# A change to a kernel

A Trainium2 kernel in raw Bass. Each change is traced through the code before it is run; then its result is given, and at the end why.

## The inputs

From the reference program:

~~~python
kernel_name = 'mk_xattn_seq_d4_seqx_r4_0c6d8c'
~~~

The reference program's inputs, by name, type and shape:

~~~text
x: float32 [2, 1024, 256]
ctx_1024: float32 [2, 77, 256]
mask_1xS2_bf0: bool [1, 77]
L0_xattn_norm1_scale: float32 [256]
L0_xattn_norm2_scale: float32 [256]
L0_xattn_Wq: float32 [256, 256]
L0_xattn_bq: float32 [256]
L0_xattn_Wk: float32 [256, 256]
L0_xattn_bk: float32 [256]
L0_xattn_Wv: float32 [256, 256]
L0_xattn_bv: float32 [256]
L0_xattn_Wz: float32 [256, 256]
L0_xattn_bz: float32 [256]
L0_xattn_Wgz: float32 [256, 256]
L0_xattn_bgz: float32 [256]
L0_xattn_Wgh: float32 [256, 256]
L0_xattn_bgh: float32 [256]
L0_xattn_Wg1: float32 [256, 64]
L0_xattn_bg1: float32 [64]
L0_xattn_Wg2: float32 [64, 256]
L0_xattn_bg2: float32 [256]
L0_xattn_Wgc1: float32 [256, 64]
L0_xattn_bgc1: float32 [64]
L0_xattn_Wgc2: float32 [64, 256]
L0_xattn_bgc2: float32 [256]
L0_xattn_Awq: float32 [256, 256]
L0_xattn_abq: float32 [256]
L0_xattn_Awk: float32 [256, 256]
L0_xattn_abk: float32 [256]
L0_xattn_Awv: float32 [256, 256]
L0_xattn_abv: float32 [256]
L0_xattn_Awo: float32 [256, 256]
L0_xattn_abo: float32 [256]
L0_xattn_Wf1: float32 [256, 1024]
L0_xattn_bf1: float32 [1024]
L0_xattn_Wf2: float32 [1024, 256]
L0_xattn_bf2: float32 [256]
L1_xattn_norm1_w: float32 [256]
L1_xattn_norm1_b: float32 [256]
L1_xattn_norm2_w: float32 [256]
L1_xattn_norm2_b: float32 [256]
L1_xattn_norm3_w: float32 [256]
L1_xattn_norm3_b: float32 [256]
L1_xattn_gamma1: float32 [256]
L1_xattn_gamma2: float32 [256]
L1_xattn_fc1_w: float32 [4, 256]
L1_xattn_fc1_b: float32 [4]
L1_xattn_fc2_w: float32 [256, 4]
L1_xattn_fc2_b: float32 [256]
L2_xattn_Wq: float32 [256, 256]
L2_xattn_bq: float32 [256]
L2_xattn_Wk: float32 [256, 256]
L2_xattn_bk: float32 [256]
L2_xattn_Wv: float32 [256, 256]
L2_xattn_bv: float32 [256]
L2_xattn_Wo: float32 [256, 256]
L2_xattn_ln_gamma: float32 [256]
L2_xattn_ln_beta: float32 [256]
L3_xattn_m_norm_w: float32 [256]
L3_xattn_in_proj_w: float32 [256, 1288]
L3_xattn_conv_w: float32 [768, 4]
L3_xattn_conv_b: float32 [768]
L3_xattn_dt_bias: float32 [8]
L3_xattn_A_log: float32 [8]
L3_xattn_D_skip: float32 [8]
L3_xattn_gnorm_w: float32 [512]
L3_xattn_out_proj_w: float32 [512, 256]
L3_xattn_ca_ln_w: float32 [256]
L3_xattn_ca_ln_b: float32 [256]
L3_xattn_Wq: float32 [256, 256]
L3_xattn_Wk: float32 [256, 256]
L3_xattn_Wv: float32 [256, 256]
L3_xattn_Wo: float32 [256, 256]
~~~

## The kernel

This version passes the check below. Parts that the changes do not touch are left out, as marked.

~~~python
# ... lines 1 to 3 stand in the diff
from concourse import mybir
F32 = mybir.dt.float32
BF16 = mybir.dt.bfloat16
I32 = mybir.dt.int32
U8 = mybir.dt.uint8
ALU = mybir.AluOpType
ACT = mybir.ActivationFunctionType
AX = mybir.AxisListType
P = 128
B, S, D, M = 2, 1024, 256, 77
DC = D // P
T = 512
J = S // T
SUB = T // P
# ... lines 18 to 27 left out
    vec, at = {}, 0
# ... lines 29 to 51 left out
CONST = {"ident": (0, 128), "mean": (128, 256), "last": (256, 384),
         "future": (396, 524), "ones": (524, 652), "steep": (390, 391), "eps6": (652, 653), "eps5": (653, 654), "neg": (660, 661), "sel": (661, 665), "half": (665, 667), "head": (667, 675), "row": (675, 678), "same": (678, 806), "copy": (806, 934), "pick": (934, 938), "unit": (938, 942), "later": (942, 943), "first": (943, 944)}
NCONST = 944
NPARTS = 6
def constants():
# ... lines 57 to 60 left out
    put("ident", np.eye(P))
# ... lines 62 to 75 left out
    put("half", (p[:, None] // 16 % 2 == np.arange(2)) * 16 ** -0.5)
# ... lines 77 to 84 left out
    put("first", r < 12)
# ... lines 86 to 93 left out
def xattn_stack_kernel(nc, xT, ctxT, mask, maskc, vecs, m0, m1, m2, rows6, consts, outT):
    vcol, nvec, mats, sizes = layout()
    with ExitStack() as ctx:
# ... lines 97 to 99 left out
        SHARED = (
            (("count", 1), ("q3b_mm", 1), ("sel_mm", J)),
# ... lines 102 to 109 left out
            (("g", 8 * (SWEEPS_BF + SWEEPS_F + 1)), ("dme0", 8)),
            (("z", 4 * J), ("dme1", 8)),
            (("zg", 4 * J), ("ldt", 1), ("dtx0", 8)),
            (("okc", 4), ("dtx1", 8)),
            (("dd", 4), ("dm0", 8)),
# ... lines 115 to 132 stand in the diff
            (("b1_pn", B * J), ("x41", J)),
            (("d_ln", 2 * B), ("ef0", 2 * J)),
            (("d_r", 2 * B), ("ef1", 2 * J)),
            (("b1_ex", B * J), ("xs0", J)),
            (("b1_pt", B * J), ("xs1", J)),
# ... lines 138 to 141 left out
        before, home = {}, {}
# ... lines 143 to 148 left out
        for names in STARTED.values():
# ... lines 150 to 154 left out
        def sem(name):
            name = home.get(name, name)
            if name not in sems:
                sems[name] = ctx.enter_context(nc.semaphore(name))
            return sems[name]
        def after(name, n):
            return sem(name), n + before.get(name, 0)
        X = sb("X", [P, DC, B, S])
# ... lines 163 to 173 left out
        IR = sb("IR", [P, B * J, SUB])
# ... lines 175 to 177 left out
        ps = ctx.enter_context(nc.psum_tensor("ps", [P, 8, 512], F32))
        def cn(name, rows=P):
            return CN[0:rows, CONST[name][0]:CONST[name][1]]
# ... lines 181 to 249 left out
        MXP = [VB[:, b * 1024:b * 1024 + T].rearrange("p (s n) -> p s n", s=SUB) for b in range(B)]
# ... lines 251 to 256 left out
        KEPT = sb("KEPT", [P, DC * B * M + 2 * D + 2 * P + B * 32])
        NXS = KEPT[:, 0:DC * B * M].rearrange("p (c n) -> p c n", c=DC)
        ECA, ECB = (KEPT[:, DC * B * M + k * D:DC * B * M + (k + 1) * D] for k in range(2))
# ... lines 260 to 277 left out
        UTK = c4r.take(SUB, P)
        USR = c4r.take(B, S)
        YSR = c4r.take(B, S)
        MN = c4r.take(B, SUB * J)
        assert c4r.at <= lower
        PE1 = [PX[n][:, 0:8 * T] for n in range(2)]
# ... lines 284 to 296 stand in the diff
        PT1 = [a[0:M, 0, :] for a in XC1]
        c7 = Carver(0)
        XBW = XBC * (T + TAPS - 1)
        xb = [c7.take(XBW) for _ in range(B)]
# ... lines 301 to 326 left out
        XT, WX, SE, YT = ([xb[b][:, k:k + 512] for b in range(B)] for k in (1024, 1536, 2048, 2560))
        LAM, ETR, DTR, LR = (ef[0][:, k * T:(k + 1) * T] for k in range(4))
        WR, RR = (ef[1][:, k * T:(k + 1) * T] for k in range(2))
        WM, EEN = (VB[:, k * T:(k + 1) * T].rearrange("p (s n) -> p s n", s=SUB) for k in range(2))
# ... lines 331 to 346 left out
        class Chain:
# ... lines 348 to 357 left out
            def turn(self):
# ... lines 359 to 363 left out
        def mm(out, lhsT, rhs, first=True, last=True):
            return nc.tensor.matmul(out, lhsT, rhs, start=first, stop=last)
# ... lines 366 to 373 left out
        def bc(a, n, axis):
            a = a.unsqueeze(axis)
            shape = list(a.shape)
            shape[axis] = n
            return a.broadcast_to(shape)
# ... lines 379 to 384 left out
        def rows(q):
            return slice(32 * q, 32 * q + 32)
# ... lines 387 to 425 left out
        def norm_dve(dve, p, j, src, rt, out, mean, xc=None, sq=None, units=BS, at=bank, between=None, then=None):
            if mean:
                for b in units:
                    nc.vector.tensor_tensor(sq[b][:, 0, :], src(b)[:, 0], src(b)[:, 1], ALU.add).then_inc(sem("norm_sum"), 1)
                for b in units:
                    dve.wait_ge(*after("norm_mean", CENTRED[p] + n2(j, b)))
                    nc.vector.tensor_tensor(xc[b], src(b), bc(at(b, 0), DC, 1), ALU.subtract).then_inc(sem("norm_xc"), 1)
# ... lines 433 to 437 left out
            for b in units:
                dve.wait_ge(*after("norm_rt", NORMS[p] + n2(j, b)))
                nc.vector.tensor_tensor(out(b), xc[b] if mean else src(b), bc(rt[b], DC, 1), ALU.mult).then_inc(sem("norm_xn"), 1)
# ... lines 441 to 453 left out
        def prep_act(act, p):
            act.wait_ge(*after("kv_vp", LAYER[p] + 1))
            if PARTS[p] == 1:
                nc.scalar.activation(VS[:, 0, :, :].rearrange("m b n -> m (b n)"), ps[0:M, V_BANK[p], :], ACT.Copy).then_inc(sem("kv_vs"), 1)
                return
            act.wait_ge(*after("vz", 1))
            for k in range(2):
                half = slice(16 * k, 16 * k + 16)
# ... lines 462 to 464 left out
        def prep_dve(dve, p, bias):
            for g in range(2):
                keys = ps[:, K_BANK[p] + g, 0:B * M]
                dve.wait_ge(*after("kv_kp", 2 * LAYER[p] + g + 1))
                if p == "a3":
                    nc.vector.scalar_tensor_tensor(out=KF[:, 0, g, :, :], in0=keys.rearrange("p (b m) -> p b m", b=B), scalar=32 ** -0.5,
                                                   in1=bc(KEEP[:, :], B, 1), op0=ALU.mult, op1=ALU.mult).then_inc(sem("kv_kb"), 1)
                for k in range(PARTS[p]) if p != "a3" else ():
                    nc.vector.tensor_scalar(KF[:, k, g, :, :].rearrange("p b m -> p (b m)"), keys, v(bias, g),
                                            32 ** -0.5 if PARTS[p] == 1 else cn("half")[:, k:k + 1], ALU.add, ALU.mult).then_inc(sem("kv_kb"), 1)
# ... lines 475 to 511 left out
                    last = nc.tensor.transpose(bank(b, 0)[:, s * P:(s + 1) * P], MXP[b][:, s, :], cn("ident"))
# ... lines 513 to 563 left out
        def maxima_dve(dve, p, j, second=None):
            for i, (g, k) in enumerate(key_sets(p)):
                for b in BS:
# ... lines 567 to 570 left out
                    nc.vector.tensor_reduce(where[:, :, :, i] if PARTS[p] == 1 else where[:, :, 2 * k:2 * k + 2, 2 * g:2 * g + 2],
                                            ps[:, 4 * b:4 * b + 4, 0:HALF].rearrange("p r (s m) -> p r s m", m=M), AX.X, ALU.max, negate=True).then_inc(sem("att_mx"), 1)
# ... lines 573 to 597 left out
        def mamba_order():
            for j in range(J):
# ... lines 600 to 623 left out
                for s in range(SUB):
# ... lines 625 to 634 left out
        def xs(b, j):
            return X[:, :, b, tj(j)]
        @block.sync
        def _(sp):
# ... lines 639 to 654 left out
            with sp.Fori(0, J) as j:
                for b in BS:
                    sp.wait_ge(*after("y", n2(j, b)))
                    sp.dma_start(outT[:, :, b, tj(j)], X[:, :, b, tj(j)]).then_inc(sem("st"), 16)
            sp.wait_ge(*after("st", 16 * B * J))
        @block.gpsimd
        def _(pool):
            nc.gpsimd.dma_start(X[:, :, :, :].rearrange("p c b s -> p (c b s)"), xT).then_inc(sem("ld_x"), 16)
# ... lines 663 to 671 left out
            def shares(q):
                pool.wait_ge(*after("b1_ri", q + 1))
                pr = PR[q % B][q // B][:, 0:4, 0:M]
                nc.gpsimd.tensor_tensor(pr, pr, bc(RS[:, q % B, q // B, 0:4], M, 2), ALU.mult).then_inc(sem("b1_pn"), 1)
# ... lines 676 to 678 left out
            nc.gpsimd.memset(MX4.rearrange("p t n -> p (t n)"), 0.0).then_inc(sem("mz"), 1)
# ... lines 680 to 682 left out
            for k in range(2):
                nc.gpsimd.memset(ONE2[:, k, 16 * k:16 * k + 16], 1.0).then_inc(sem("oz"), 1)
            for q in UNITS[B:]:
                shares(q)
            for mo in range(DC):
# ... lines 688 to 694 stand in the diff
                nc.gpsimd.memset(STATE[b], 0.0).then_inc(sem("m0"), 1)
            h3 = lambda a: a.rearrange("p (h n) -> p h n", h=HM)
            for piece, b, j, s in mamba_order():
                if piece == "s1":
                    q = B * j + b
                    pool.wait_ge(*after(of("dtx", b), 4 * j + s + 1))
                    nc.gpsimd.tensor_tensor(h3(WX[b]), h3(XT[b]), bc(WM[:, s, 32 * q:32 * q + HM], PD, 2), ALU.mult).then_inc(sem(of("wx", b)), 1)
            for b in BS:
                pool.wait_ge(*after(of("y7", b), SUB * J))
            nc.gpsimd.memset(VB[:, 0:B * 1024], 0.0).then_inc(sem("mz"), 1)
        @block.tensor
        def _(pe):
            pe.wait_ge(*after("ld_cn", 16))
            def spare(to, n):
                mm(ps[:, to, 0:n], cn("ident"), CN[:, 0:n])
            for n in range(3):
                spare(0, T)
# ... lines 712 to 722 left out
            for c in range(DC):
                last = nc.tensor.transpose(ps[:, 6, c * P:(c + 1) * P], F6C[:, c * P:(c + 1) * P], cn("ident"))
            last.then_inc(sem("s_mm"), 1)
            pe.wait_ge(*after("e6", 1))
            for c in range(DC):
                last = nc.tensor.transpose(ps[:, 7, c * P:(c + 1) * P], E6[:, c * P:(c + 1) * P], cn("ident"))
# ... lines 729 to 733 left out
            for n in range(2):
                spare(3, T)
            wk_, wz = w("WkT", 2), w("WzT", 2)
            for j in range(J):
                for b in BS:
# ... lines 739 to 753 left out
                    for t, to in ((FT6, 6), (ET6, 7)):
                        for c in range(DC):
                            last = mm(ps[:, to, 0:P], t[:, c, :], t[:, c, :], c == 0, c == DC - 1)
# ... lines 757 to 783 left out
                for b in BS:
                    pe.wait_ge(*after("gg", n2(j, b)))
                    for k, (lo, mo, to) in enumerate(((0, 0, 3), (0, 1, 1), (64, 0, 0), (64, 1, 2))):
                        if k == 2:
                            pe.wait_ge(*after("zg", nk(j, 4, 2 * b + 1)))
                        mm(bank(b, to), WA[lo:lo + 64, mats["Wg2c"][1] + mo * P:mats["Wg2c"][1] + (mo + 1) * P], GG[b][lo:lo + 64, :]).then_inc(sem("gam_mm"), 1)
# ... lines 790 to 832 left out
            def counted():
                pe.wait_ge(*after("okc", 2 * B))
                mm(ps[0:1, 1, T - 8:T - 4], cn("ones")[:, 0:1], OKC[:, :]).then_inc(sem("count"), 1)
# ... lines 836 to 892 left out
            def scores1(q, at):
                b, span = part_of(q)
# ... lines 895 to 905 left out
                    last = nc.tensor.transpose(at[0:M, s * P:(s + 1) * P], PR[q % B][q // B][:, s, 0:M], cn("ident"))
                last.then_inc(sem("b1_tr"), 1)
            def mlp(j):
                items = MLP[j]
                for i in range(len(items) + 1):
                    for b in BS:
                        at = bank(b, i % 2)
                        if i >= 2 and i < len(items):
                            read = items[i - 2]
# ... lines 915 to 922 left out
                            else:
                                pe.wait_ge(*after("ff", nk(j, 16, 2 * read + b)))
# ... lines 925 to 964 left out
            for n in range(2):
                spare(0, T)
# ... lines 967 to 972 left out
            spare(3, T)
            spare(3, 256)
# ... lines 975 to 980 left out
            spare(3, 256)
# ... lines 982 to 984 left out
            spare(1, T)
            spare(1, T)
            spare(1, 192)
            for q in UNITS[B:]:
                turned1(q, bank1(q, 1))
            for q in UNITS:
                pe.wait_ge(*after("b1_pt", q + 1))
                last = mm(ps[rows(q), 0, :], NF[0:M, q % B, :], PT1[q])
# ... lines 993 to 1001 left out
            spare(2, 256)
            pe.wait_ge(*after("u5", 1))
            mm(ps[:, 3, :], G6, U5).then_inc(sem("wu_mm"), 1)
            spare(2, 448)
            pe.wait_ge(*after("wu", 1))
            mm(ps[:, 4, :], cn("same"), WU).then_inc(sem("var_mm"), 1)
            def linear(mo, to):
                for q in UNITS:
                    last = mm(ps[:, to + q, :], ECA[rows(q), mo * P:(mo + 1) * P], U5[rows(q)])
                last.then_inc(sem("e_mm"), 1)
            spare(2, 384)
            pe.wait_ge(*after("v_ln", 1))
            linear(0, 4)
            spare(2, 256)
            pe.wait_ge(*after("q3c", 1))
            pe.wait_ge(*after("u6", 1))
            for s in range(SUB):
                last = nc.tensor.transpose(ps[:, 1, s * P:(s + 1) * P], U6[:, s * P:(s + 1) * P], cn("ident"))
            last.then_inc(sem("ut_mm"), 1)
            spare(2, 448)
            pe.wait_ge(*after("ut", 1))
            for q in UNITS:
                mm(ps[:, q, :], cn("copy")[rows(q)], U6[rows(q)]).then_inc(sem("rep_mm"), 1)
            pe.wait_ge(*after("xev", 1))
# ... lines 1026 to 1062 stand in the diff
                    k = 4 * i + g
                    last = mm(ps[rows(g), KEEPS[n], :], UTK[:, g, 32 * (B * i + b):32 * (B * i + b) + 32], PE1[n % 2][:, k * T:(k + 1) * T], i == 0, i == 1)
                last.then_inc(sem("o6_mm"), 1)
            def den(n):
                pe.wait_ge(*after("o6c", n + 1))
                mm(ps[:, KEEPS[n], :], cn("row")[:, 1:2].broadcast_to([P, P]), O6[n]).then_inc(sem("den_mm"), 1)
            def output(n):
                pe.wait_ge(*after("oo", n + 1))
# ... lines 1071 to 1132 stand in the diff
            queries2(0, [0])
            den(3)
            pe.wait_ge(*after("x2", 6))
            queries2(0, [1])
            output(3)
            pe.wait_ge(*after("x2", 4 * B))
# ... lines 1139 to 1145 left out
            def first_squares(g):
                for b in BS:
# ... lines 1148 to 1150 left out
                    else:
                        pe.wait_ge(*after("ra_sqs", b + 1))
                        mm(bank(0, 2 + b), cn("mean"), SQA[b][:, 0, :]).then_inc(sem("ra_ms"), 1)
# ... lines 1154 to 1173 left out
            for piece, b, j, s in mamba_order():
# ... lines 1175 to 1177 left out
                if piece == "in":
# ... lines 1179 to 1181 left out
                    elif k == 0 and b == 0:
                        pe.wait_ge(*after("ra_xn", 1))
                    elif k == 0:
                        pe.wait_ge(*after("ra_xn", 2))
# ... lines 1186 to 1228 left out
                elif piece == "rows":
# ... lines 1230 to 1232 left out
                    pe.wait_ge(sem("rows"), 1)
                    pe.wait_ge(*after(of("iev", 1), 6))
                    for k in range(SUB):
                        last = nc.tensor.transpose(ps[:, 6, k * P:(k + 1) * P], LR[:, k * P:(k + 1) * P], cn("ident"))
# ... lines 1237 to 1239 left out
                        last = nc.tensor.transpose(ps[:, 5, k * P:(k + 1) * P], WR[:, k * P:(k + 1) * P], cn("ident"))
                    last.then_inc(sem("rows_mm"), 1)
                    pe.wait_ge(sem("ltm"), 1)
                    mm(ps[:, 7, :], cn("last"), RN[0]).then_inc(sem("een_mm"), 1)
                elif piece == "sel":
                    pe.wait_ge(sem("lparts"), 1)
                    pe.wait_ge(sem("ld_sel"), 16)
                    if j:
                        pe.wait_ge(*after(of("y7", 0), SUB * j))
# ... lines 1249 to 1295 left out
                        last = nc.tensor.transpose(bank(b, 0)[:, c * P:(c + 1) * P], CV[b][:, c, sub], cn("ident"))
                    last.then_inc(sem(of("xt_mm", b)), 1)
                    nc.tensor.transpose(bank(b, 1)[:, 0:P], CV[b][:, 4, sub], cn("ident"))
# ... lines 1299 to 1324 left out
                elif piece == "out":
                    pe.wait_ge(*after(of("y7", b), SUB * j + SUB))
# ... lines 1327 to 1373 left out
        def _(act):
            act.wait_ge(*after("ld_cn", 16))
            act.wait_ge(*after("ld_vec", 16))
            def squares1(q):
                b, span = part_of(q)
                nc.scalar.activation(SQR1[q], X[:, :, b, span], ACT.Square).then_inc(sem("norm_sq"), 1)
# ... lines 1380 to 1394 left out
            for t, k in ((FT6, 6), (ET6, 7)):
                act.wait_ge(*after("s_mm", k - 5))
                nc.scalar.activation(t, ps[:, k, 0:DC * P].rearrange("p (c n) -> p c n", c=DC), ACT.Copy).then_inc(sem("ft6"), 1)
# ... lines 1398 to 1400 left out
            nc.scalar.activation(GS, ps[:, 7, 0:P], ACT.Copy, scale=D ** -0.5).then_inc(sem("g6"), 1)
# ... lines 1402 to 1405 left out
            for j in range(J):
# ... lines 1407 to 1414 left out
                for b in BS:
                    act.wait_ge(*after("z", nk(j, 4, 2 * b + 1)))
                    nc.scalar.activation(Z16[:, :, b, tj(j)], Z[:, :, b, tj(j)], ACT.Copy).then_inc(sem("z16"), 1)
# ... lines 1418 to 1427 left out
                for b in BS:
                    for k, (dst, bias, to) in enumerate(((GB[b][:, 0], v("bg2", 0), 3), (GB[b][:, 1], v("bg2", 1), 1),
                                                         (SQ[b][:, 0], v("bgc2", 0), 0), (SQ[b][:, 1], v("bgc2", 1), 2))):
                        act.wait_ge(*after("gam_mm", nk(j, 8, 4 * b + k)))
                        nc.scalar.activation(dst, bank(b, to), ACT.Sigmoid, bias=bias).then_inc(sem("gam"), 1)
# ... lines 1433 to 1439 left out
            def gates(j, to=UG, between=None):
                for q in range(2 * B):
# ... lines 1442 to 1444 left out
                    for mo in range(DC):
                        act.wait_ge(*after("hm", nk(j, 8, 2 * q + mo)))
                        act.wait_ge(*after("h", nk(j, 8, 4 + 2 * q + mo)))
                        nc.scalar.activation(to[b][mo], bank(b, 2 * jj + mo), ACT.Sigmoid).then_inc(sem("g"), 1)
# ... lines 1449 to 1475 left out
            for n, (b, mo) in enumerate(AHEAD):
                act.wait_ge(*after("vx_mm", n + 1))
                act.wait_ge(*after("h", 8 * (SWEEPS_BF + SWEEPS_F + 1) + 6 + 2 * b))
                nc.scalar.activation(VX[b][:, mo, :], bank(b, mo), ACT.Copy).then_inc(sem("vx"), 1)
# ... lines 1480 to 1502 left out
            def weighted(q):
                b, span = part_of(q)
                act.wait_ge(*after("norm_xn", NORMS["l1"] + q + 1))
                for c in range(DC):
                    nc.scalar.activation(X[:, c, b, span], XC1[q][:, c, :], ACT.Identity, bias=v("l1b2", c), scale=v("l1w2", c)).then_inc(sem("f"), 1)
# ... lines 1508 to 1511 left out
            def turned1(q, at):
                act.wait_ge(*after("b1_tr", q + 1))
                nc.scalar.activation(PT1[q], at[0:M, :], ACT.Copy).then_inc(sem("b1_pt"), 1)
            def mlp(j):
                for i, item in enumerate(MLP[j]):
                    if item in ("square", "scores"):
                        nc.scalar.preload_act_table_set("natural_log_exp_and_others")
                    for b in BS:
# ... lines 1520 to 1526 left out
                        elif item == "turned":
# ... lines 1528 to 1546 left out
            for q in UNITS[B:]:
                b, span = part_of(q)
                act.wait_ge(*after("norm_xn", NORMS["l1"] + q + 1))
                nc.scalar.activation(X[:, 0, b, span], XC1[q][:, 0, :], ACT.Identity, bias=v("l1b2", 0), scale=v("l1w2", 0)).then_inc(sem("f"), 1)
# ... lines 1551 to 1555 left out
            act.wait_ge(*after("h4_mm", 1))
            nc.scalar.activation(U5, ps[:, 0, :], ACT.Gelu, bias=v("fc1b")).then_inc(sem("h4"), 1)
            nc.scalar.preload_act_table_set("natural_log_exp_and_others")
            nc.scalar.activation(cb("A"), v("alog"), ACT.Exp).then_inc(sem("expa"), 1)
            act.wait_ge(*after("var_mm", 1))
            nc.scalar.activation(VR, ps[:, 4, :], ACT.Ln, bias=cn("eps5")).then_inc(sem("v_ln"), 1)
            act.wait_ge(*after("v_ln", 1))
            nc.scalar.activation(VR, VR, ACT.Exp, scale=-0.5).then_inc(sem("v_r"), 1)
            def linear(mo):
                act.wait_ge(*after("e_mm", mo + 1))
                nc.scalar.activation(XE[mo], ps[:, 4:8, :].rearrange("p q n -> p (q n)"), ACT.Copy).then_inc(sem("xev"), 1)
            linear(0)
            act.wait_ge(*after("ut_mm", 1))
            nc.scalar.activation(UTK.rearrange("p s n -> p (s n)"), ps[:, 1, :], ACT.Copy).then_inc(sem("ut"), 1)
            for q in UNITS[:B]:
                b, span = part_of(q)
                act.wait_ge(*after("rep_mm", q + 1))
                nc.scalar.activation(USR[:, b, span], ps[:, q, :], ACT.Copy).then_inc(sem("us"), 1)
            for q in UNITS[B:]:
                b, span = part_of(q)
                act.wait_ge(*after("rep_mm", B * J + q + 1))
# ... lines 1577 to 1584 stand in the diff
                nc.scalar.activation(RD[n], ps[:, KEEPS[n], :], ACT.Ln).then_inc(sem("d_ln"), 1)
                act.wait_ge(*after("d_ln", n + 1))
                nc.scalar.activation(RD[n], RD[n], ACT.Exp, scale=-1.0).then_inc(sem("d_r"), 1)
            for n in range(2 * B):
                if n == 1:
# ... lines 1590 to 1598 stand in the diff
                for b in BS:
                    for mo in range(DC):
                        act.wait_ge(*after("q2_mm", nk(j, 4, 2 * b + mo)))
                        if j == 0 and b and mo:
                            act.wait_ge(*after("x2_mm", 4 * B))
                        nc.scalar.activation(QS[b][:, mo, :], bank(b, 2 * j + mo), ACT.Identity, bias=v("bq2", mo)).then_inc(sem("att_q"), 1)
            def first_roots(g, b):
                for u in BS:
# ... lines 1607 to 1612 left out
                    elif b == 0:
                        act.wait_ge(*after("ra_ms", u + 1))
# ... lines 1615 to 1625 left out
            for piece, b, j, s in mamba_order():
                n = 4 * j + s
                if piece == "in":
# ... lines 1629 to 1640 left out
                    nc.scalar.activation(XB[b][:, k, TAPS - 1:], inbank(b, j, k), ACT.Copy)
# ... lines 1642 to 1652 left out
                elif piece == "sq":
                    act.wait_ge(*after("x3", 4 * J))
                    for u in BS:
                        nc.scalar.activation(SQ7[u], X[:, :, u, T:2 * T], ACT.Square).then_inc(sem("norm_sq"), 1)
# ... lines 1657 to 1667 left out
                elif piece == "rows":
                    prep_act(act, "a3")
                    act.wait_ge(sem("rows_mm"), 1)
                    nc.scalar.activation(RN[0], ps[:, 6, :], ACT.Copy).then_inc(sem("ltm"), 1)
# ... lines 1672 to 1675 left out
                elif piece == "sel":
# ... lines 1677 to 1679 left out
                    nc.scalar.activation(AE[j], ps[:, 3, :], ACT.Identity, bias=cn("first"), scale=cn("later")).then_inc(sem("ab"), 1)
# ... lines 1681 to 1700 left out
                elif piece == "s1":
# ... lines 1702 to 1711 left out
                    nc.scalar.activation(XT[b], bank(b, 0), ACT.Copy).then_inc(sem(of("dtx", b)), 1)
                    act.wait_ge(*after(of("g7_mm", b), n + 1))
                    nc.scalar.activation(BT[b], bank(b, 1)[:, 0:P], ACT.Copy).then_inc(sem(of("bt", b)), 1)
# ... lines 1715 to 1719 left out
                elif piece == "out":
                    act.wait_ge(*after(of("y7", b), SUB * j + SUB))
# ... lines 1722 to 1748 left out
        def _(dve):
# ... lines 1750 to 1757 left out
            TT(CXC, CX[:, :, :], bc(ps[:, 4, 0:B * M], DC, 1), ALU.subtract).then_inc(sem("cn_xc"), 1)
# ... lines 1759 to 1761 left out
            def normed1(q):
                b, span = part_of(q)
                dve.wait_ge(*after("norm_rt", NORMS["r1"] + q + 1))
                TT(XN[:, :, b, span], X[:, :, b, span], bc(RTR1[q], DC, 1), ALU.mult).then_inc(sem("norm_xn"), 1)
# ... lines 1766 to 1845 left out
            def sweep(j, dst, gate=lambda q: UGB[q % B], opg=OPG, z=Z, aa=AAB, gz=GZB, between=None, last=False):
                for q in range(2 * B + 1):
                    if q == 2 and between:
                        between()
                    if q >= 1:
                        jj, b = (q - 1) // B, (q - 1) % B
                        span = slice(1, T + 1)
# ... lines 1853 to 1855 left out
                        half = slice(jj * T, (jj + 1) * T)
# ... lines 1857 to 1859 left out
                        for mo in range(DC):
                            first = dst[:, mo, b, 0, T * jj:T * jj + 1]
                            nc.vector.tensor_tensor_scan(dst[:, mo, b, jj, span], aa[b][:, mo, :], gz[b][:, mo, :],
                                                         first, ALU.mult, ALU.add).then_inc(sem("h"), 1)
# ... lines 1864 to 1877 left out
            def counted():
                dve.wait_ge(*after("count", 1))
# ... lines 1880 to 1905 left out
            def added0(j):
                for b in BS:
                    for mo in range(DC):
                        xd = X[:, mo, b, tj(j)]
# ... lines 1910 to 1916 left out
            def normed0(j):
                if j == 0:
                    dve.wait_ge(*after("wf1", 2))
                for b in BS:
                    dve.wait_ge(*after("norm_rt", NORMS["r2"] + n2(j, b)))
                    TT(XCM[j][b], xs(b, j), bc(RTB[b], DC, 1), ALU.mult).then_inc(sem("norm_xn"), 1)
            def mlp_added(j):
                for b in BS:
                    dve.wait_ge(*after("f2_mm", n2(j, b)))
                    for mo in range(DC):
                        xd = X[:, mo, b, tj(j)]
                        ins = STT(out=xd, in0=bank(b, 2 + mo), scalar=v("bf2", mo), in1=xd, op0=ALU.add, op1=ALU.add)
                    ins.then_inc(sem("x1"), 1)
            def weighted1(q):
                b, span = part_of(q)
                dve.wait_ge(*after("norm_xn", NORMS["l1"] + q + 1))
                TS(X[:, 1, b, span], XC1[q][:, 1, :], v("l1w2", 1), v("l1b2", 1), ALU.mult, ALU.add).then_inc(sem("fd"), 1)
            def context1(units, at, between=None, then=None):
                dve.wait_ge(*after("x1", units[-1] + 1))
                norm_dve(dve, "l1", 0, lambda q: X[:, :, part_of(q)[0], part_of(q)[1]], RT1, lambda q: XC1[q], True, XC1, SQ1, units, at("mean"), between, then)
                for q in units:
# ... lines 1938 to 1940 left out
                    ch.link(nc.vector.tensor_reduce(MX[:, b, k, 0:4], sc, AX.X, ALU.max, negate=True))
                    TT(PR[b][k][:, 0:4, 0:M], sc, bc(MX[:, b, k, 0:4], M, 2), ALU.add).then_inc(sem("b1_sh"), 1)
                for q in units:
                    dve.wait_ge(*after("b1_ex", q + 1))
                    b, k = q % B, q // B
                    ch.link(nc.vector.tensor_reduce(RS[:, b, k, 0:4], PR[b][k][:, 0:4, 0:M], AX.X, ALU.add))
                    nc.vector.reciprocal(RS[:, b, k, 0:4], RS[:, b, k, 0:4]).then_inc(sem("b1_ri"), 1)
            def ahead_added(*at):
                if at in ((), (0, 1)):
                    for n, (b, mo) in enumerate(AHEAD):
                        dve.wait_ge(*after("vx", n + 1))
                        xd = X[:, mo, b, tj(0)]
                        ins = TT(xd, xd, VX[b][:, mo, :], ALU.add)
# ... lines 1954 to 1965 left out
            TS(NEG3[:, :].rearrange("p (h m) -> p h m", h=4), bc(KEEP[:, :], 4, 1), cn("neg"), None, ALU.mult)
# ... lines 1967 to 1990 left out
            for q in UNITS[B:]:
                b, span = part_of(q)
                dve.wait_ge(*after("rep_mm", q + 1))
                nc.vector.tensor_copy(USR[:, b, span], ps[:, q, :]).then_inc(sem("us"), 1)
            for q in UNITS[:B]:
                b, span = part_of(q)
                dve.wait_ge(*after("rep_mm", B * J + q + 1))
                TS(YSR[:, b, span], ps[:, 4 + q, :], cn("row")[:, 2:3], None, ALU.add).then_inc(sem("ys"), 1)
            for c in range(4):
                TS(w("Wout", 4)[:, c, :], w("Wout", 4)[:, c, :], v("gnw", c), None, ALU.mult)
            def maxima(i, at):
                dve.wait_ge(*after("p1", i + 1))
                nc.vector.tensor_reduce(MN[:, 0, 2 * i:2 * i + 2], ps[:, at:at + 4, :].rearrange("p (t k) n -> p t (k n)", t=2), AX.X, ALU.max,
# ... lines 2004 to 2021 stand in the diff
            def scaled(n):
                dve.wait_ge(*after("d_r", n + 1))
                dve.wait_ge(*after("o6c", n + 1))
                TT(O6[n], O6[n], RD[n], ALU.mult).then_inc(sem("oo"), 1)
            def added(n):
                b, half = n // 2, n % 2
# ... lines 2028 to 2047 stand in the diff
            kept(2)
            added(1)
            scaled(2)
            added(2)
            kept(3)
            scaled(3)
            added(3)
            dve.wait_ge(*after("x2", 4 * B))
            dve.wait_ge(*after("mz", 3))
            def added2(j):
                for b in BS:
                    for mo in range(DC):
                        xd = X[:, mo, b, tj(j)]
                        dve.wait_ge(*after("o2_mm", nk(j, 4, 2 * b + mo)))
                        STT(out=xd, in0=bank(b, mo), scalar=cb("xb2", mo), in1=xd, op0=ALU.add, op1=ALU.add).then_inc(sem("o2"), 1)
                dve.wait_ge(*after("o2", nk(j, 4, 3)))
            def weighted2(j):
                for b in BS:
                    dve.wait_ge(*after("norm_xn", NORMS["x3"] + n2(j, b)))
                    for c in range(DC):
                        TS(X[:, c, b, tj(j)], XC[b][:, c, :], v("lg2", c), v("lb2", c), ALU.mult, ALU.add).then_inc(sem("x3"), 1)
# ... lines 2069 to 2072 left out
            def first_normed():
                for b in BS:
                    dve.wait_ge(*after("norm_rt", NORMS["x3"] + b + 1))
                    TT(XC[b], XC[b], bc(RT2[b], DC, 1), ALU.mult).then_inc(sem("norm_xn"), 1)
                weighted2(0)
                dve.wait_ge(*after("x3", 4))
                for b in BS:
                    ins = TT(SQA[b], X[:, :, b, 0:T], X[:, :, b, 0:T], ALU.mult)
# ... lines 2081 to 2089 left out
            for b in BS:
                TT(SQ2[b][:, 0, :], X[:, 0, b, tj(0)], X[:, 1, b, tj(0)], ALU.add).then_inc(sem("norm_sum"), 1)
            for b in BS:
                dve.wait_ge(*after("norm_mean", CENTRED["x3"] + b + 1))
                TT(XC[b], xs(b, 0), bc(bank(b, 0), DC, 1), ALU.subtract).then_inc(sem("norm_xc"), 1)
            attn_dve(dve, "a2", 1, first_sums, None, first_normed)
            for b in BS:
                dve.wait_ge(*after("ra_rt", b + 1))
                TT(XN3[b], X[:, :, b, 0:T], bc(RTA[b], DC, 1), ALU.mult).then_inc(sem("ra_xn"), 1)
# ... lines 2099 to 2101 left out
            TS(IDB, cn("ident"), 1.0, None, ALU.mult)
# ... lines 2103 to 2106 left out
            def conv(b, j, first):
                dve.wait_ge(*after(of("iev", b), 10 * j + first + 2))
                if first == 4 and j == 0:
# ... lines 2110 to 2118 left out
            def sums3(j):
                for u in BS:
                    TT(SQL[u][:, 0, :], X[:, 0, u, tj(j)], X[:, 1, u, tj(j)], ALU.add).then_inc(sem("norm_sum"), 1)
            def centred3(j):
                for u in BS:
                    dve.wait_ge(*after("norm_mean", CENTRED["l3"] + n2(j, u)))
                    TT(XL[u], xs(u, j), bc(bank(0, 2 + u), DC, 1), ALU.subtract).then_inc(sem("norm_xc"), 1)
# ... lines 2126 to 2132 left out
            def scaled3(j):
                for u in BS:
                    dve.wait_ge(*after("norm_rt", NORMS["l3"] + n2(j, u)))
                    TT(XL[u], XL[u], bc(RTL[u], DC, 1), ALU.mult).then_inc(sem("norm_xn"), 1)
# ... lines 2137 to 2146 left out
            for piece, b, j, s in mamba_order():
# ... lines 2148 to 2168 left out
                elif piece == "xq":
                    for u in BS:
                        dve.wait_ge(*after("norm_rt", NORMS["r3"] + u + 1))
                        TT(XN3[B + u], X[:, :, u, T:2 * T], bc(RT7[u], DC, 1), ALU.mult).then_inc(sem("norm_xn"), 1)
                elif piece == "dt":
# ... lines 2174 to 2184 left out
                    ins.then_inc(sem("rows"), 1)
                    dve.wait_ge(sem("rows"), 1)
# ... lines 2187 to 2190 left out
                    TT(WR.rearrange("p (s n) -> p s n", s=SUB), nls, lr[:, :, P - 1:P].broadcast_to([P, SUB, P]), ALU.add).then_inc(sem("led"), 1)
# ... lines 2192 to 2199 left out
                elif piece == "s2":
                    dve.wait_ge(*after(of("dme", b), n + 1))
                    TT(DM[b], DM[b], bc(bank(b, 1)[:, P:2 * P], HM, 1), ALU.mult).then_inc(sem(of("dm", b)), 1)
# ... lines 2203 to 2220 left out
                elif piece == "out":
# ... lines 2222 to 2228 left out
                    for mo in range(DC):
                        xd, t = X[:, mo, b, j * T:(j + 1) * T], (YT[b], SE[b])[mo]
# ... lines 2231 to 2234 left out
            def output3(j):
                for b in BS:
                    for mo in range(DC):
                        xd = X[:, mo, b, tj(j)]
# ... lines 2239 to 2325 left out
~~~

## The check

Each version is built for the chip and then run in the instruction-level simulator with its race detector on. The run must end, and the outputs must be finite and agree with the reference within bounds. A version can fail by a data race, a semaphore race, a deadlock, NaN or inf, wrong values, a read of memory that it has not written, or a refusal by the build. The simulator fills memory that was never written with NaN and refuses most reads of bytes that still belong to an earlier tile.

## Change 1, to the kernel above

~~~diff
--- before.py
+++ after.py
@@ -1,3 +1,4 @@
+import itertools
 from contextlib import ExitStack
 import numpy as np
 import concourse.bass as bass
@@ -115,18 +116,18 @@
             (("xr", B * J), ("dtr", 1), ("dm1", 8)),
             (("wf1", 2), ("wx0", 8)),
             (("ad", 4), ("iev0", 10 * J)),
-            (("p1", 12), ("g7_mm0", 8)),
+            (("p1", 14), ("g7_mm0", 8)),
             (("rep_mm", 8), ("ra_sqs", B), ("g7_mm1", 8)),
-            (("mn", 12), ("ra_ms", B), ("s70", 8)),
+            (("mn", 14), ("ra_ms", B), ("s70", 8)),
             (("us", 4), ("ra_ln", B), ("s71", 8)),
             (("ys", 4), ("ra_rt", B), ("yr0", 8)),
-            (("p2", 18), ("ra_xn", B), ("yr1", 8)),
-            (("mx4", B), ("y70", 8)),
-            (("mr_mm", B), ("y71", 8)),
+            (("p2", 20), ("ra_xn", B), ("yr1", 8)),
+            (("mx4", 2 * B), ("y70", 8)),
+            (("mr_mm", 2 * B), ("y71", 8)),
             (("o6c", 2 * B), ("cv0", 6 * J)),
             (("oo", 2 * B), ("cv1", 6 * J)),
-            (("um", B), ("wx1", 8)),
-            (("p2e", 18), ("iev1", 10 * J)),
+            (("um", 2 * B), ("wx1", 8)),
+            (("p2e", 20), ("iev1", 10 * J)),
             (("e_mm", 2), ("o6_mm", 4 * B), ("dm_mm0", 8)),
             (("den_mm", 2 * B), ("dm_mm1", 8)),
             (("b1_ri", B * J), ("x40", J)),
@@ -284,13 +285,9 @@
         XE = [PX[1][:, mo * 4 * T:(mo + 1) * 4 * T] for mo in range(DC)]
         O6 = [QS[n // 2][:, n % 2, :] for n in range(2 * B)]
         RD = [XC[n // 2][:, n % 2, :] for n in range(2 * B)]
-        TILES = {0: ((0, 2, 0), (2, 3, 2), (3, 5, 0), (5, 6, 2), (6, 8, 0)),
-                 1: ((0, 2, 0), (2, 3, 2), (3, 5, 0), (5, 6, 2), (6, 8, 0)),
-                 2: ((0, 2, 0), (2, 4, 4), (4, 6, 0), (6, 8, 4)),
-                 3: ((0, 2, 0), (2, 4, 4), (4, 6, 0), (6, 8, 4))}
-        DONE = (0, 5, 10, 14, 18)
+        TILES = ((0, 2, 0), (2, 3, 2), (3, 5, 0), (5, 6, 2), (6, 8, 0))
         KEEPS = (3, 3, 3, 7)
-        OUTS = (2, 6)
+        OUTS = ((4, 6), (4, 6), (4, 6), (2, 6))
         MX4 = VB[:, 0:J * SUB * P].rearrange("p (t n) -> p t n", n=P)
         XC1, SQ1 = XC + QS, ST + [PT[b][:, 0:2] for b in range(B)]
         RT1 = RTB + [PT[b][:, 2] for b in range(B)]
@@ -688,7 +685,7 @@
                 pool.wait_ge(*after("xev", mo + 1))
                 xd = X[:, mo, :, :].rearrange("p b (h t) -> p h b t", h=J)
                 nc.gpsimd.tensor_tensor(xd, xd, XE[mo].rearrange("p (h b t) -> p h b t", h=J, b=B), ALU.add).then_inc(sem("xe"), 1)
-            pool.wait_ge(*after("um", B))
+            pool.wait_ge(*after("um", 2 * B))
             nc.gpsimd.memset(VB[:, 0:B * 1024], 0.0).then_inc(sem("mz"), 1)
             pool.wait_ge(*after("x3", 4 * J))
             for b in BS:
@@ -1026,37 +1023,45 @@
             for q in UNITS:
                 mm(ps[:, 4 + q, :], GS[rows(q)], U6[rows(q)]).then_inc(sem("rep_mm"), 1)
             pe.wait_ge(*after("us", B * J))
-            spare(0, T)
-            spare(0, 256)
-            def maxima(i, to, times=1):
-                for g in tuple(range(4)) * times:
+            linear(1, 0)
+            turn = itertools.count()
+            def strip():
+                return rows(next(turn) % 4)
+            def maxima(i, to):
+                for g in range(4):
                     t, half = 2 * i + g // 2, g % 2
-                    last = mm(ps[:, to + g, :], USR[rows(g), 0, t * P:(t + 1) * P], YSR[rows(g), 0, half * T:(half + 1) * T])
+                    r = strip()
+                    last = mm(ps[:, to + g, :], USR[r, 0, t * P:(t + 1) * P], YSR[r, 0, half * T:(half + 1) * T])
                 last.then_inc(sem("p1"), 1)
-            def maxima1(t):
-                if t >= 2:
-                    pe.wait_ge(*after("mn", t + 3))
-                for half in range(2):
-                    g = 2 * (t % 2) + half
-                    last = mm(ps[:, 4 + g, :], USR[rows(g), 1, t * P:(t + 1) * P], YSR[rows(g), 1, half * T:(half + 1) * T])
+            def maxima1(t, times=1):
+                b, k = t // 8, t % 8
+                if t >= 6:
+                    pe.wait_ge(*after("mn", t - 3))
+                for n in range(2 * times):
+                    half, r = n % 2, strip()
+                    last = mm(ps[:, 4 + 2 * (t % 2) + half, :], USR[r, b, k * P:(k + 1) * P], YSR[r, b, half * T:(half + 1) * T])
                 last.then_inc(sem("p1"), 1)
-            def turned(b, to):
-                pe.wait_ge(*after("mx4", b + 1))
-                for t in range(SUB * J):
-                    last = nc.tensor.transpose(ps[:, to + t // 4, (t % 4) * P:(t % 4 + 1) * P], MX4[:, t, :], cn("ident"))
+            def turned(n):
+                pe.wait_ge(*after("mx4", n + 1))
+                if n:
+                    pe.wait_ge(*after("p2e", 5 * n - 1))
+                for t in range(SUB):
+                    last = nc.tensor.transpose(ps[:, 2 if n else 0, t * P:(t + 1) * P], MX4[:, 4 * (n % 2) + t, :], cn("ident"))
                 last.then_inc(sem("mr_mm"), 1)
-            def weights(n, m, read):
+            def weights(n, m):
                 b, half = n // 2, n % 2
-                first, past, to = TILES[n][m]
-                if read:
-                    pe.wait_ge(*after("p2e", read))
+                first, past, to = TILES[m]
+                if m < 2:
+                    pe.wait_ge(*after("um", n + 1))
+                if m != 1 and n + m:
+                    pe.wait_ge(*after("p2e", 5 * n + max(0, m - 1)))
                 for k in range(first, past):
-                    g = k % 4
-                    last = mm(ps[:, to + k - first, :], YSR[rows(g), b, k * P:(k + 1) * P], USR[rows(g), b, half * T:(half + 1) * T])
+                    r = strip()
+                    last = mm(ps[:, to + k - first, :], YSR[r, b, k * P:(k + 1) * P], USR[r, b, half * T:(half + 1) * T])
                 last.then_inc(sem("p2"), 1)
             def values(n, i):
                 b = n // 2
-                pe.wait_ge(*after("p2e", DONE[n + 1] if i else DONE[n] + (3 if n < 2 else 2)))
+                pe.wait_ge(*after("p2e", 5 * n + (5 if i else 3)))
                 if i == 0 and n in (1, 2):
                     pe.wait_ge(*after("d_ln", n))
                 for g in range(4):
@@ -1071,62 +1076,62 @@
                 for mo in range(DC):
                     if n:
                         pe.wait_ge(*after("x2", 2 * (n - 1) + mo + 1))
-                    mm(ps[:, OUTS[mo], :], ECB[:, mo * P:(mo + 1) * P], O6[n]).then_inc(sem("x2_mm"), 1)
+                    mm(ps[:, OUTS[n][mo], :], ECB[:, mo * P:(mo + 1) * P], O6[n]).then_inc(sem("x2_mm"), 1)
             def queries2(j, batches):
                 lin_pe(pe, "q2_mm", j, w("Wq2", 2), lambda b, c: X[:, c, b, tj(j)], (2 * j, 2 * j + 1), None, batches)
             pe.wait_ge(*after("ys", B * J))
             maxima(0, 4)
-            maxima(1, 0, 2)
+            pe.wait_ge(*after("xev", 2))
+            maxima(1, 0)
             pe.wait_ge(*after("mn", 1))
-            maxima(2, 4, 2)
-            pe.wait_ge(*after("mn", 2))
-            maxima(3, 0, 2)
-            pe.wait_ge(*after("mn", 3))
-            linear(1, 4)
-            pe.wait_ge(*after("mn", 4))
-            turned(0, 0)
-            pe.wait_ge(*after("xev", 2))
-            maxima1(0)
-            maxima1(1)
-            pe.wait_ge(*after("um", 1))
-            weights(0, 0, 0)
-            weights(0, 1, 0)
-            maxima1(2)
-            weights(0, 2, 1)
-            maxima1(3)
-            weights(0, 3, 2)
-            maxima1(4)
+            maxima1(4, 2)
+            maxima1(5, 2)
+            turned(0)
+            maxima1(6)
+            weights(0, 0)
+            weights(0, 1)
+            maxima1(7)
+            weights(0, 2)
+            maxima1(8)
+            weights(0, 3)
+            maxima1(9)
             values(0, 0)
-            weights(0, 4, 3)
-            maxima1(5)
-            weights(1, 0, 5)
-            weights(1, 1, 4)
-            maxima1(6)
+            weights(0, 4)
+            turned(1)
             values(0, 1)
-            weights(1, 2, 6)
-            maxima1(7)
+            maxima1(10)
+            weights(1, 0)
+            weights(1, 1)
+            maxima1(11)
+            weights(1, 2)
             den(0)
-            weights(1, 3, 7)
-            turned(1, 4)
+            maxima1(12)
+            weights(1, 3)
             values(1, 0)
-            weights(1, 4, 8)
+            maxima1(13)
+            weights(1, 4)
+            turned(2)
             values(1, 1)
-            pe.wait_ge(*after("um", 2))
-            weights(2, 0, 10)
-            weights(2, 1, 0)
+            maxima1(14)
+            weights(2, 0)
+            weights(2, 1)
+            maxima1(15)
+            weights(2, 2)
             den(1)
-            weights(2, 2, 11)
+            weights(2, 3)
+            values(2, 0)
+            weights(2, 4)
+            turned(3)
+            values(2, 1)
             output(0)
-            weights(2, 3, 12)
-            values(2, 0)
-            weights(3, 0, 13)
-            values(2, 1)
-            weights(3, 1, 14)
+            weights(3, 0)
+            weights(3, 1)
             output(1)
+            weights(3, 2)
             den(2)
-            weights(3, 2, 15)
-            weights(3, 3, 16)
+            weights(3, 3)
             values(3, 0)
+            weights(3, 4)
             output(2)
             values(3, 1)
             pe.wait_ge(*after("x2", 2))
@@ -1577,8 +1582,8 @@
                 nc.scalar.activation(YSR[:, b, span], ps[:, 4 + q, :], ACT.Identity, bias=cn("row")[:, 2:3]).then_inc(sem("ys"), 1)
             linear(1)
             def weights(n, m):
-                first, past, to = TILES[n][m]
-                act.wait_ge(*after("p2", DONE[n] + m + 1))
+                first, past, to = TILES[m]
+                act.wait_ge(*after("p2", 5 * n + m + 1))
                 nc.scalar.activation(PE1[n % 2][:, first * T:past * T], ps[:, to:to + past - first, :].rearrange("p k n -> p (k n)"), ACT.Exp).then_inc(sem("p2e"), 1)
             def den(n):
                 act.wait_ge(*after("den_mm", n + 1))
@@ -1590,9 +1595,9 @@
                     act.wait_ge(*after("xe", 2))
                 elif n:
                     act.wait_ge(*after("o6_mm", 2 * n - 2))
-                for m in range(len(TILES[n])):
+                for m in range(len(TILES)):
                     weights(n, m)
-                    if n and m == (2 if n == 1 else 1):
+                    if n and m == 2:
                         den(n - 1)
             den(3)
             def queries2(j):
@@ -2004,18 +2009,22 @@
                                         negate=True).then_inc(sem("mn"), 1)
             def maxima1(t):
                 at = 4 + 2 * (t % 2)
-                dve.wait_ge(*after("p1", t + 5))
-                nc.vector.tensor_reduce(MN[:, 1, t:t + 1], ps[:, at:at + 2, :].rearrange("p k n -> p (k n)"), AX.X, ALU.max, negate=True).then_inc(sem("mn"), 1)
-            def turned(b):
-                dve.wait_ge(*after("mn", 8 * b + 4))
-                if b == 0:
+                dve.wait_ge(*after("p1", t - 1))
+                nc.vector.tensor_reduce(MN[:, t // 8, t % 8:t % 8 + 1], ps[:, at:at + 2, :].rearrange("p k n -> p (k n)"), AX.X, ALU.max, negate=True).then_inc(sem("mn"), 1)
+            def turned(n):
+                b, half = n // 2, n % 2
+                dve.wait_ge(*after("mn", 4 * n + 2))
+                if n == 0:
                     dve.wait_ge(*after("mz", 2))
-                else:
-                    dve.wait_ge(*after("mr_mm", 1))
-                nc.vector.tensor_copy(MX4.rearrange("p t (g n) -> p t g n", g=4)[:, :, :, 6], bc(MN[:, b, :], 4, 2)).then_inc(sem("mx4"), 1)
-            def lowered(b, at):
-                dve.wait_ge(*after("mr_mm", b + 1))
-                TT(USR[:, b, :], USR[:, b, :], ps[:, at:at + 2, :].rearrange("p k n -> p (k n)"), ALU.add).then_inc(sem("um"), 1)
+                elif n > 1:
+                    dve.wait_ge(*after("mr_mm", n - 1))
+                nc.vector.tensor_copy(MX4[:, 4 * half:4 * half + 4].rearrange("p t (g n) -> p t g n", g=4)[:, :, :, 6],
+                                      bc(MN[:, b, 4 * half:4 * half + 4], 4, 2)).then_inc(sem("mx4"), 1)
+            def lowered(n):
+                b, half = n // 2, n % 2
+                dve.wait_ge(*after("mr_mm", n + 1))
+                span = USR[:, b, half * T:(half + 1) * T]
+                TT(span, span, ps[:, 2 if n else 0, :], ALU.add).then_inc(sem("um"), 1)
             def kept(n):
                 dve.wait_ge(*after("o6_mm", 2 * n + 2))
                 nc.vector.tensor_copy(O6[n], ps[:, KEEPS[n], :]).then_inc(sem("o6c"), 1)
@@ -2028,20 +2037,31 @@
                 for mo in range(DC):
                     xd = X[:, mo, b, half * T:(half + 1) * T]
                     dve.wait_ge(*after("x2_mm", 2 * n + mo + 1))
-                    TT(xd, ps[:, OUTS[mo], :], xd, ALU.add).then_inc(sem("x2"), 1)
-            for i in range(4):
-                maxima(i, 4 * (i % 2 == 0))
+                    TT(xd, ps[:, OUTS[n][mo], :], xd, ALU.add).then_inc(sem("x2"), 1)
+            maxima(0, 4)
+            maxima(1, 0)
             turned(0)
-            lowered(0, 0)
-            for t in range(6):
-                maxima1(t)
-            kept(0)
-            for t in range(6, 8):
+            maxima1(4)
+            lowered(0)
+            for t in range(5, 8):
                 maxima1(t)
             turned(1)
-            lowered(1, 4)
+            maxima1(8)
+            lowered(1)
+            maxima1(9)
+            kept(0)
+            maxima1(10)
+            maxima1(11)
+            turned(2)
+            maxima1(12)
+            lowered(2)
+            maxima1(13)
+            kept(1)
+            maxima1(14)
+            maxima1(15)
+            turned(3)
             scaled(0)
-            kept(1)
+            lowered(3)
             dve.wait_ge(*after("xe", 2))
             scaled(1)
             added(0)
~~~

### Trace

1. The hunks in order.
- `import itertools`.
- SHARED sizes: `p1`, `mn` 12→14; `p2`, `p2e` 18→20; `mx4`, `mr_mm`, `um` B→2B (4).
- `TILES` becomes one five-entry tuple, `DONE` is removed, and `OUTS` becomes per n (banks 4, 6; for n=3 banks 2, 6).
- gpsimd waits `um` 2B before clearing VB.
- PE helpers: two spares are replaced by `linear(1, 0)`. A rotating `strip()` is added, with new `maxima`, `maxima1`, `turned`, `weights` and `values`.
- PE order: `linear(1, 4)` and the `mn` waits go; `xev` 2 now stands between `maxima(0, 4)` and `maxima(1, 0)`.
- ACT: `weights` indexing, five tiles for each n, `den` after m=2.
- DVE: `maxima1`, `turned`, `lowered` work by halves, in a new order.

2. Semaphore totals. `p1`: `maxima` 0 and 1, then `maxima1` 4..15, gives 2+12=14. `mn` matches at 14. `p2` and `p2e` are 4·5=20. `mx4`, `mr_mm` and `um` have four each. All agree with SHARED.

3. `maxima1` handshake. DVE waits `p1` at t-1: t=4 needs 3, t=8 needs 7, t=15 needs 14, and these are exactly the counts after that product. PE at t≥6 waits `mn` t-3: t=6 needs 3, the increment for t=4, whose banks 4 and 5 it reuses. t=15 needs 12, the increment for t=13, banks 6 and 7. PE t=4 waits `mn` 1, after DVE has read banks 4..7. This closes.

4. `turned`. DVE n=0 waits `mn` 2 (columns 0..3 from two `maxima`). n=1 needs 6 (t=7), n=2 needs 10 (t=11), n=3 needs 14. MX4 halves alternate: n=2 waits `mr_mm` 1, n=3 waits `mr_mm` 2, each being the transpose that read that half. On PE, n=0 writes bank 0 after `mx4` 1, which follows `mn` 2, hence after the read of banks 0..3. For n≥1 it writes bank 2 and waits `p2e` 5n-1: 4, 9, 14, the m=3 tile that last used bank 2. Closed.

5. `lowered(n)` rewrites half of USR. Are older `maxima1` reads of that half finished? `lowered(2)` changes b=1, columns 0..511, read by t=8..11. PE issues all of these before `turned(2)`, matmuls complete in program order, and `mr_mm` 3 follows. `lowered(3)` comes after t=15 in the same way. `weights` at m<2 waits `um` n+1. Closed.

6. `weights` banks. m=0, n=1: waits `p2e` 5, the m=4 read of banks 0 and 1. m=1 uses bank 2, after `um`, which follows the transpose there. m=2 waits 5n+1, m=3 waits 5n+2, m=4 waits 5n+3. Each names the previous reader of its bank. PE1 has two halves; ACT's `o6_mm` 2n-2 wait covers n=2 and n=3. `strip()` picks any 32-row group of the replicas, with both operands on the same rows; different row tiles into one bank also deserve a look. Within `maxima1(4, 2)`, row strips differ for repeated writes to banks 4 and 5: strip k, k+1, k+2, k+3, so bank 4 is written from strips k and k+2. The printed earlier `maxima(..., 2)` rewrote a bank from the same strip. The Trainium skill's PSUM page says two writes from different row tiles to one bank must not overlap. Here a write to bank 5 stands between them, but both could still be in flight together. It is a possible hazard only, and whether the simulator models it is not shown.

7. Deadlock order. DVE `kept(0)` waits `o6_mm` 2, from `values(0, 1)`. PE reaches it after `turned(1)` (`mx4` 2, already issued by DVE) and `p2e` 5. PE's `maxima1(9)` precedes and DVE has consumed it. `kept(1)` stands before `maxima1(14)`; PE's `values(1, 1)` needs `mx4` 3 and `p2e` 10, neither depending on later DVE work. `den(1)` on ACT stands after `weights(2, 2)`, which PE issues before its `den(1)`; `values(2, 0)` waits `d_ln` 2, reachable. No cycle is found.

8. Outputs. `output(0)` writes banks 4 and 6 after `turned(3)`, which waits `mx4` 4 and so `mn` 14: t=14 and t=15 are read. `values(3, 0)` writes bank 7 later still. `output(3)` writes bank 2 after `p2e` 20 in `values(3, 1)`. Closed.

9. `linear(1, 0)`. PE's definition is `last = mm(ps[:, to + q, :], ECA..., U5...)`, so with `to`=0 the product for mo=1 lies in banks 0..3. The overwrite of banks 0..3 itself is safe: `us` B*J says the four copies of them are done. Who reads the product? ACT: `act.wait_ge(*after("e_mm", mo + 1))`, then `activation(XE[mo], ps[:, 4:8, :]...)`. That helper has no bank argument; no hunk touches it, and the ACT hunk keeps `linear(1)` as context. So ACT reads banks 4..7 for mo=1, while the product is in 0..3.

10. What orders that read against the new occupant of banks 4..7? PE after `linear(1, 0)` does `pe.wait_ge(*after("ys", B * J))`, then `maxima(0, 4)`, which writes banks 4, 5, 6, 7. `ys` reaches 4 when ACT's two YSR activations and DVE's two finish. ACT's `linear(1)` comes after its YSR activations, so `ys` says nothing of it. ACT needs only `e_mm` 2, which PE raised before `maxima(0, 4)`. PE's `xev` 2 wait stands after `maxima(0, 4)`. In the old order `mn` 3 and then `linear(1, 4)`, with `xev` 2 before `maxima1(0)`, enclosed the read.

11. Overlap in time: once the last `ys` arrives, PE streams four 512-column products into banks 4..7, while ACT reads 4·512 columns of the same banks, about 1.7 µs at one element a cycle. DVE's `maxima(0, 4)` also reads banks 4..7 after `p1` 1, with no wait on `xev`; the PSUM page counts even two engines' reads of one bank × quadrant as a collision. Nothing orders any of these pairs.

12. Values: XE[1] would also receive old GS·U6 products or maxima products in place of ECA·U5, and gpsimd adds XE[1] into X. So wrong values follow even without detection.

13. Weighing. The unordered PE write and ACT read of banks 4..7 holds on every schedule and is met before any output comparison. The wrong residual comes later. The row-strip question in step 6 is only possible. The forecast is a data race at `maxima(0, 4)` against ACT's `linear(1)`.

Verdict before the run: it fails with a data race (chance of passing: 3 in 100).

### Result

The version failed with a data race.

~~~text
PsumBankConflict: PSUM bank conflict (core 0): Activation READ(ps) and the earlier DVE READ(ps) both use PSUM bank 4, partitions 0-31, and nothing orders them: the earlier instruction is DVE instruction #290 and engine Activation is only synchronized with DVE instructions through #289.
Prior Instruction I-5017 : DVE TensorScalarPtr wait:S[rep_mm_ra_sqs_g7_mm1]>=5 out=[dt.float32@AR_set+4608:[[26640, 128], [1, 512]]] in=[dt.float32@ps_set+2048:[[4096, 128], [1, 512]], dt.float32@CN_set+677:[[944, 128], [1, 1]]] op0=AluOpType.add reverse0=False op1=AluOpType.bypass reverse1=False apply_transpose=False is_tensor_scalar_addr=False is_scalar_tensor_tensor=False is_tensor_tensor_scan=False negate_second_output=False  update:S[ys_ra_rt_yr0]++1
Current Instruction I-3667 : ACT Activation wait:S[e_mm_o6_mm_dm_mm0]>=2 out=[dt.float32@AR_set+16648:[[26640, 128], [1, 2048]]] in=[dt.float32@ps_set+2048:[[4096, 128], [1, 2048]], 0, 1, 0] func=ActivationFunctionType.Copy  update:S[xev]++1
~~~

## Trying a fix

Step 9 found the fault. The message's Activation read at `ps_set+2048`, 2048 columns, waiting for `e_mm` 2, is `linear(1)` on banks 4..7. Its reported partner is not `maxima(0, 4)` but DVE #290, the `YSR` read of bank 4 for q=0. ACT needs the product's bank.

~~~diff
--- before.py
+++ after.py
@@ -1567,7 +1567,7 @@
             act.wait_ge(*after("v_ln", 1))
             nc.scalar.activation(VR, VR, ACT.Exp, scale=-0.5).then_inc(sem("v_r"), 1)
-            def linear(mo):
+            def linear(mo, at=4):
                 act.wait_ge(*after("e_mm", mo + 1))
-                nc.scalar.activation(XE[mo], ps[:, 4:8, :].rearrange("p q n -> p (q n)"), ACT.Copy).then_inc(sem("xev"), 1)
+                nc.scalar.activation(XE[mo], ps[:, at:at + 4, :].rearrange("p q n -> p (q n)"), ACT.Copy).then_inc(sem("xev"), 1)
             linear(0)
             act.wait_ge(*after("ut_mm", 1))
@@ -1581,5 +1581,5 @@
                 act.wait_ge(*after("rep_mm", B * J + q + 1))
                 nc.scalar.activation(YSR[:, b, span], ps[:, 4 + q, :], ACT.Identity, bias=cn("row")[:, 2:3]).then_inc(sem("ys"), 1)
-            linear(1)
+            linear(1, 0)
             def weights(n, m):
                 first, past, to = TILES[m]
~~~

ACT now reads banks 0..3. `us` 4 precedes the product, `e_mm` 2 precedes this read, and `xev` 2 precedes `maxima(1, 0)`, so the bank's earlier and later users are ordered. `linear(0)` keeps bank 4, and no count or space changes. The remaining risk is the unsynchronised pair of row strips into each bank of `maxima1(4, 2)` and `maxima1(5, 2)`, or a fault hidden later. A pass is likely. Chance of passing: 85 in 100.

The patched version failed with a data race.

~~~text
PsumBankConflict: PSUM bank conflict (core 0): PE WRITE(ps) and the earlier PE WRITE(ps) both use PSUM bank 4, partitions 0-31, and nothing orders them: the earlier instruction is PE instruction #834 and engine PE is only synchronized with PE instructions through #829. PSUM collision: two Tensor Engine matmuls from different row tiles (stationary operands at SBUF partitions 0 and 64, tiling mode 32x128) write the same PSUM bank quadrant (partitions 0-127 and 0-127) without ordering. The PE array runs different row tiles of one tiling mode concurrently; on trn2 this is NRT error 1004 (PSUM_COLLISION) at 4 or more fp32 columns per matmul and silently wrong sums at 1-2 columns. Order the two with a semaphore wait, or put them on different banks. (neuron-cc's scheduler fences such pairs, in a pass concourse does not run; Tile serializes the accesses to each PSUM bank.)
[cut]
~~~

### A second try, on top of the first

The bank read of the first try is past: the run now reaches a fault which that one hid, the one step 6 suspected. PE #834 writes bank 4 and a later PE matmul writes it from another row tile, partitions 0 and 64. By the code, `maxima(0, 4)` and `maxima(1, 0)` take eight strips, so `maxima1(4, 2)` writes banks 4, 5, 4, 5 from strips 0, 1, 2, 3. Its `mn` 1 wait covers only `maxima(0, 4)`, consistent with #829; nothing separates the repeats. `maxima1(5, 2)` does the same in banks 6 and 7. The `strip()` call inside the repeat loop set this off. A repair can keep each bank on one strip through the repeats; a wait between them would spoil the back-to-back repeats. The message's tail is cut.

~~~diff
--- before.py
+++ after.py
@@ -1036,8 +1036,9 @@
             def maxima1(t, times=1):
                 b, k = t // 8, t % 8
+                strips = strip(), strip()
                 if t >= 6:
                     pe.wait_ge(*after("mn", t - 3))
                 for n in range(2 * times):
-                    half, r = n % 2, strip()
+                    half, r = n % 2, strips[n % 2]
                     last = mm(ps[:, 4 + 2 * (t % 2) + half, :], USR[r, b, k * P:(k + 1) * P], YSR[r, b, half * T:(half + 1) * T])
                 last.then_inc(sem("p1"), 1)
~~~

Repeats now use strips 0, 1 in banks 4, 5 and strips 2, 3 in banks 6, 7, so each bank stays on one row tile. The two calls take four strips fewer in all, which leaves the later rotation unchanged. Later `maxima1` calls wait for `mn`, and `weights` for `p2e` or `um`, before a bank changes strip. Semaphore counts stay. A fault further on remains possible, but none shows in the recount. Chance of passing: 86 in 100.

The patched version passed the check.

The pass confirms the two patches together: ACT's `linear(1)` reads banks 0 to 3, and each repeat in `maxima1` stays on one row strip per bank. It does not prove either patch alone, and the patched version was not run on a chip. This is a cure. It adds no wait and keeps the repeats and the new order; it gives up only the change of strip between repeats into one bank.

## Why change 1 failed

The first fault falls under the rule on the PSUM page: two engines may not touch one bank and quadrant unordered, reads included. Before the change, `linear(1, 4)` followed `maxima(0, 4)`, which stood behind PE's wait for `ys` B*J, so ACT's read came after DVE's YSR reads. In the new place PE has waited for `us` B*J but not for `ys`, while ACT's unchanged `linear(1)`, released by `e_mm` 2, still reads banks 4 to 7.

The second fault has its rule on the same page: different row tiles may not write one bank at the same time, and software has to keep them apart. Issue order on PE is not enough. Before the change, the repeats of `maxima(i, to, 2)` took `rows(g)` for bank `to + g`, so each bank kept its strip.

A chip can be harmed by both. A collision can corrupt reads, and by the code `XE[1]` takes the wrong banks in any case. Colliding row tiles raise error 1004 at this width, by the message.

The trace in hindsight. Step 9 decided it: ACT reads banks 4 to 7 while the product lies in 0 to 3. Steps 10 and 11 named other pairs of the same cause, PE's `maxima(0, 4)` writes and DVE's maxima read. Both are unordered by the code, but the reported pair, DVE's YSR read against ACT, was missed.

Step 1 is false in "the `mn` waits go": PE's waits for `mn` 2, 3 and 4 go, while `mn` 1 stays, as step 3 uses it. It is also false in saying that DVE's `maxima1` works by halves: that helper still reduces one tile `t` over two banks, and only `turned` and `lowered` go by halves.

Step 6 is false in "m=1 uses bank 2, after `um`, which follows the transpose there": for n=0 the transpose writes bank 0, and bank 2 was last read by DVE's `maxima(1, 0)`, which `um` 1 also follows.

Step 6's row-strip doubt was right, and the run of the first try settles it: the simulator models the hazard and refuses the two writes to bank 4. Step 13 set it aside as "only possible". Step 12's wrong values were not shown by any run.

To carry over. When a matmul product is moved to other PSUM banks, check that the evacuating read moves with it, and that every other engine's access to the same bank and quadrant is ordered before or after that read, since ACT and DVE reads there also conflict. When row strips rotate, check that a bank changes strip only after a wait or an explicit drain that covers its last write.
